# A change to a kernel

A Trainium2 kernel in Tile for eight cores. Each change is traced through the code before it is run; then its result is given, and at the end why.

## The inputs

From the reference program:

~~~python
kernel_name = 'mk_adj_resnorm_d1_adj_r2_9131c3'
_drawn_inputs = setup_float32
def setup_float32(seed: int=0):
    np.random.seed(seed)
    _w = jnp.asarray
    def _rec_inputs():
        import jax
        import jax.numpy as jnp
        _gk = jax.random.key(0)
        x = -0.0005963 + 1.001 * jax.random.normal(jax.random.fold_in(_gk, 1), (2048, 256), jnp.float32)
        _a = jax.random.bernoulli(jax.random.fold_in(_gk, 2), 0.00390625, (2048, 2048))
        _af = _a.astype(jnp.float32)
        adj = _af
        return (x, adj)
    x, adj = _rec_inputs()
    def _L0_gnn_setup():
        import jax, jax.numpy as jnp
        import numpy as np
        N = 3072
        D_IN = 256
        D_OUT = 256
        DENSITY = 0.005
        key = jax.random.key(0)
        ks = jax.random.split(key, 12)
        x = jax.random.normal(ks[0], (N, D_IN), dtype=jnp.float32)
        adj_a = (jax.random.uniform(ks[1], (N, N)) < DENSITY).astype(jnp.float32)
        adj_b = (jax.random.uniform(ks[2], (N, N)) < DENSITY).astype(jnp.float32)
        W_sa = jax.random.normal(ks[3], (D_IN, D_OUT), dtype=jnp.float32) * (1.414 / np.sqrt(D_IN + D_OUT))
        a_sa = jax.random.normal(ks[4], (1, 2 * D_OUT), dtype=jnp.float32) * (1.414 / np.sqrt(1 + 2 * D_OUT))
        stdv = 1.0 / np.sqrt(D_OUT)
        W_gcnb = jax.random.uniform(ks[5], (D_IN, D_OUT), minval=-stdv, maxval=stdv, dtype=jnp.float32)
        b_gcnb = jax.random.uniform(ks[6], (D_OUT,), minval=-stdv, maxval=stdv, dtype=jnp.float32)
        s = 1.0 / np.sqrt(2 * D_IN)
        Wa = jax.random.uniform(ks[7], (1, 2 * D_IN), minval=-s, maxval=s, dtype=jnp.float32)
        ba = jax.random.uniform(ks[8], (1,), minval=-s, maxval=s, dtype=jnp.float32)
        Wb = jax.random.uniform(ks[9], (1, 2 * D_IN), minval=-s, maxval=s, dtype=jnp.float32)
        bb = jax.random.uniform(ks[10], (1,), minval=-s, maxval=s, dtype=jnp.float32)
        return {'x': x, 'adj_a': adj_a, 'adj_b': adj_b, 'W_sa': W_sa, 'a_sa': a_sa, 'W_gcnb': W_gcnb, 'b_gcnb': b_gcnb, 'Wa': Wa, 'ba': ba, 'Wb': Wb, 'bb': bb}
    _L0_gnn_all = _L0_gnn_setup()
    _L0_gnn_in = {k: v for k, v in _L0_gnn_all.items() if k in ('W_sa', 'a_sa', 'W_gcnb', 'b_gcnb', 'Wa', 'ba', 'Wb', 'bb')}
    del _L0_gnn_all
    return {'x': x, 'adj': adj, 'L0_gnn_W_sa': _L0_gnn_in['W_sa'], 'L0_gnn_a_sa': _L0_gnn_in['a_sa'], 'L0_gnn_W_gcnb': _L0_gnn_in['W_gcnb'], 'L0_gnn_b_gcnb': _L0_gnn_in['b_gcnb'], 'L0_gnn_Wa': _L0_gnn_in['Wa'], 'L0_gnn_ba': _L0_gnn_in['ba'], 'L0_gnn_Wb': _L0_gnn_in['Wb'], 'L0_gnn_bb': _L0_gnn_in['bb']}
def setup_float32(seed=0):
    import zlib
    import numpy as np
    out = dict(_drawn_inputs(seed))
    spreads = {}
    factors = {'L0_gnn_a_sa': 2.762, 'L0_gnn_b_gcnb': 8.0, 'L0_gnn_Wa': 2.769}
    for name, (base, spread) in spreads.items():
        noise = np.random.default_rng([zlib.crc32(name.encode()), seed]).standard_normal(out[name].shape)
        drawn = base * np.exp(spread * noise) if base else spread * noise
        out[name] = jnp.asarray(drawn.astype(out[name].dtype))
    for name, factor in factors.items():
        out[name] = (out[name] * factor).astype(out[name].dtype)
    return out
def setup_inputs():
    return {k: jnp.asarray(v).astype(jnp.bfloat16) for k, v in setup_float32(0).items()}
~~~

## The kernel

This version passes the check below.

~~~python
import concourse.bass as bass
import concourse.tile as tile
from concourse import mybir
from concourse.libnrt import PhysicalAddress, get_dma_mask_from_physical, logical_to_physical_core_id
from concourse.masks import make_identity
F32 = mybir.dt.float32
BF = mybir.dt.bfloat16
ALU = mybir.AluOpType
ACTF = mybir.ActivationFunctionType
ENG = mybir.EngineType
GROUPS = [list(range(8))]
GS = 264
HS = 258
def input_shard_spec():
    return {
        "adj": (("core_a", "core_b", "hbm"), None),
        "x": (("core_a", "core_b", "hbm"), None),
    }
def kernel(tc, ins, outs):
    nc = tc.nc
    x, adj = ins["x"], ins["adj"]
    W, a = ins["L0_gnn_W_sa"], ins["L0_gnn_a_sa"]
    Wg, bg = ins["L0_gnn_W_gcnb"], ins["L0_gnn_b_gcnb"]
    Wa, ba, Wb, bb = ins["L0_gnn_Wa"], ins["L0_gnn_ba"], ins["L0_gnn_Wb"], ins["L0_gnn_bb"]
    out = outs[0]
    with (
        tc.sbuf_pool(name="const", bufs=1) as cp,
        tc.sbuf_pool(name="work", bufs=2) as wp,
        tc.psum_pool(name="ps_tr", bufs=2) as ptr,
        tc.psum_pool(name="ps_acc", bufs=1) as pacc,
        tc.manual_schedule(engines={ENG.PE, ENG.SP, ENG.Activation, ENG.DVE, ENG.Pool}),
    ):
        xo = cp.tile([128, 2, 256], BF, name="xo")
        W_sb = cp.tile([128, 2, 256], BF, name="W_sb")
        Wg_sb = cp.tile([128, 2, 256], BF, name="Wg_sb")
        adj_sb = [cp.tile([128, 2, 1024], BF, name=f"adj{t}") for t in range(2)]
        a_row = cp.tile([1, 512], BF, name="a_row")
        wrow = cp.tile([8, 128], BF, name="wrow")
        brow = cp.tile([1, 258], BF, name="brow")
        adj_v = adj.rearrange("(p t) (g j) -> t p g j", t=2, g=2)
        nc.sync.dma_start(out=xo[:], in_=x.rearrange("(p t) d -> p t d", t=2))
        nc.scalar.dma_start(out=a_row[:], in_=a[:, :])
        nc.sync.dma_start(out=W_sb[:], in_=W.rearrange("(k p) o -> p k o", p=128))
        nc.sync.dma_start(out=Wg_sb[:], in_=Wg.rearrange("(k p) o -> p k o", p=128))
        nc.sync.dma_start(out=adj_sb[0][:, 0], in_=adj_v[0][:, 0])
        for l, w in enumerate((Wa, Wb)):
            nc.sync.dma_start(out=wrow[4 * l : 4 * l + 4, :], in_=w.rearrange("o (h f) -> (o h) f", h=4))
        nc.sync.dma_start(out=adj_sb[0][:, 1], in_=adj_v[0][:, 1])
        nc.sync.dma_start(out=adj_sb[1][:], in_=adj_v[1])
        nc.sync.dma_start(out=brow[:, 0:256], in_=bg.rearrange("(o f) -> o f", o=1))
        nc.sync.dma_start(out=brow[:, 256:257], in_=ba.rearrange("(o f) -> o f", o=1))
        nc.sync.dma_start(out=brow[:, 257:258], in_=bb.rearrange("(o f) -> o f", o=1))
        wu = cp.tile([128, 512], BF, name="wu")
        nc.vector.memset(wu[:], 0.0)
        ones = cp.tile([1, 128], BF, name="ones")
        nc.vector.memset(ones[:], 1.0)
        mhalf = cp.tile([128, 1], F32, name="mhalf")
        nc.vector.memset(mhalf[:], -0.5)
        ident = cp.tile([128, 128], BF, name="ident")
        make_identity(nc, ident[:])
        warm = cp.tile([128, 1], F32, name="warm")
        nc.scalar.activation(out=warm[:], in_=mhalf[:], func=ACTF.Exp)
        my_g = [cp.tile([128, GS], BF, name=f"my_g{t}") for t in range(2)]
        my_h = [cp.tile([128, HS], BF, name=f"my_h{t}") for t in range(2)]
        all_g = [cp.tile([128, 8, GS], BF, name=f"all_g{t}") for t in range(2)]
        all_h = [cp.tile([128, 8, HS], BF, name=f"all_h{t}") for t in range(2)]
        y_all = [cp.tile([128, 8, 256], BF, name=f"y_all{t}") for t in range(2)]
        for t in range(2):
            nc.vector.memset(my_g[t][:, 256:GS], 0.0)
            nc.vector.memset(my_h[t][:, 256:HS], 0.0)
        for t in range(2):
            nc.gpsimd.memset(y_all[t][:], 0.0)
        wu_ps = pacc.tile([128, 512], F32, name="tps")
        for _ in range(5):
            nc.tensor.matmul(wu_ps[:], lhsT=wu[:, 0:128], rhs=wu[:], start=True, stop=True)
        with tc.collective(
            replica_groups=GROUPS,
            shared_outs=[t[:] for t in (*all_g, *all_h, *y_all)],
            sems=6,
        ) as cc:
            def spread(sem, every, mine):
                inc = cc.remote_dma_broadcast_einops(every, mine, remote_sem=cc.sems[sem], repeat="R p d -> S p R d")
                cc.wait_inc(cc.sems[sem], inc, acquire=[every])
            def to_rank0(sem, every):
                for arm in tc.SwitchCoreId([ENG.Pool]):
                    rank = arm.logical % 8
                    chip = arm.logical - rank
                    def phys(lg):
                        return logical_to_physical_core_id(lg, arm.node_id_4, trn_type="TRN2")
                    root = phys(chip)
                    if rank:
                        pa = PhysicalAddress.from_phys(root, node_id=arm.node_id_4)
                        cc.remote_dma(
                            every[:, rank, :], every[:, 0, :], remote_sem=cc.sems[sem], pid=pa.pnc, routing_id=pa.rid,
                            dma_engine_mask=get_dma_mask_from_physical(arm.pa.phys, root))
                    else:
                        inc = sum(get_dma_mask_from_physical(phys(chip + r), root).bit_count() for r in range(1, 8))
                        cc.wait_inc(cc.sems[sem], inc, acquire=[every[:]])
            xoT_ps = ptr.tile([128, 2, 2, 128], BF, name="aT_ps")
            xoT = cp.tile([128, 2, 2, 128], BF, name="xoT")
            for k in range(2):
                for t in range(2):
                    nc.tensor.transpose(xoT_ps[:, k, t, :], xo[:, t, k * 128 : (k + 1) * 128], ident[:])
            nc.scalar.copy(out=xoT[:, 0], in_=xoT_ps[:, 0])
            nc.vector.tensor_copy(out=xoT[:, 1], in_=xoT_ps[:, 1])
            aB = pacc.tile([128, 512], F32, name="misc")
            nc.tensor.matmul(aB[:], lhsT=ones[:], rhs=a_row[:], start=True, stop=True)
            w32 = cp.tile([128, 2, 2], F32, name="w32")
            junk = [cp.tile([128, 256], F32, name=f"junk{k}") for k in range(2)]
            def fold_a(l):
                for k in range(2):
                    nc.vector.scalar_tensor_tensor(
                        out=junk[k][:], in0=W_sb[:, k, :], scalar=1.0, in1=aB[:, l * 256 : (l + 1) * 256],
                        op0=ALU.mult, op1=ALU.mult, accum_out=w32[:, k, l : l + 1],
                    )
            fold_a(1)
            wr = cp.tile([128, 2, 1], BF, name="wr")
            nc.vector.tensor_copy(out=wr[:], in_=w32[:, :, 1:2])
            G = [pacc.tile([128, 260], F32, name=f"G{t}") for t in range(2)]
            U = [pacc.tile([128, 260], F32, name=f"U{t}") for t in range(2)]
            def own(ps, c, t, cols, first):
                n = cols.shape[-1]
                for k in range(2):
                    nc.tensor.matmul(ps[:, c : c + n], lhsT=xoT[:, k, t, :], rhs=cols[:, k, :],
                                     start=(first and k == 0), stop=(k == 1), skip_group_check=True)
            for t in range(2):
                own(U[t], 0, t, W_sb, True)
            for t in range(2):
                own(G[t], 0, t, Wg_sb, True)
            nc.scalar.copy(out=my_g[0][:, 0:256], in_=G[0][:, 0:256])
            for t in range(2):
                own(U[t], 256, t, wr, False)
            q = cp.tile([128, 2], F32, name="q")
            for t in range(2):
                nc.scalar.activation(out=q[:, t : t + 1], in_=U[t][:, 256:257], func=ACTF.Exp, scale=-0.01)
                hi = my_g[0][:, 260 + 2 * t : 261 + 2 * t]
                nc.vector.tensor_scalar(out=hi, in0=U[t][:, 256:257], scalar1=-0.99, scalar2=None, op0=ALU.mult)
                nc.vector.scalar_tensor_tensor(out=my_g[0][:, 261 + 2 * t : 262 + 2 * t], in0=U[t][:, 256:257],
                                               scalar=-0.99, in1=hi, op0=ALU.mult, op1=ALU.subtract)
            wT = pacc.tile([128, 2, 2, 2], BF, name="tps")
            cols = cp.tile([128, 2, 2, 2], BF, name="cols")
            nc.tensor.transpose(wT[:].rearrange("p l h k -> p (l h k)"), wrow[:], ident[0:8, 0:8])
            nc.vector.tensor_copy(out=cols[:].rearrange("p h k l -> p l h k"), in_=wT[:])
            for t in range(2):
                own(G[t], 256, t, cols[:, 0], False)
                nc.vector.tensor_copy(out=my_g[t][:, 256:258], in_=G[t][:, 256:258])
            spread(0, all_g[0][:], my_g[0][:])
            nc.vector.tensor_copy(out=my_g[1][:, 0:256], in_=G[1][:, 0:256])
            spread(1, all_g[1][:], my_g[1][:])
            nc.scalar.activation(out=my_h[0][:, 0:256], in_=U[0][:, 0:256], func=ACTF.Copy, scale=q[:, 0:1])
            nc.vector.tensor_copy(out=my_h[0][:, 256:257], in_=q[:, 0:1])
            spread(2, all_h[0][:], my_h[0][:])
            nc.vector.tensor_scalar(out=my_h[1][:, 0:256], in0=U[1][:, 0:256], scalar1=q[:, 1:2],
                                    scalar2=None, op0=ALU.mult)
            nc.vector.tensor_copy(out=my_h[1][:, 256:257], in_=q[:, 1:2])
            spread(3, all_h[1][:], my_h[1][:])
            aT = [[cp.tile([128, 4, 2, 128], BF, name=f"aT{b}{g}") for g in range(2)] for b in range(2)]
            E1 = [[cp.tile([128, 4, 2, 128], BF, name=f"E{b}{g}") for g in range(2)] for b in range(2)]
            eT = [[cp.tile([128, 4, 2, 128], BF, name=f"eT{b}{g}") for g in range(2)] for b in range(2)]
            def transposes(t, g):
                ps = ptr.tile([128, 2, 4, 128], BF, name="aT_ps")
                for b in range(2):
                    for r in range(4):
                        nc.tensor.transpose(
                            ps[:, b, r, :],
                            adj_sb[t][:, g, r * 256 : (r + 1) * 256].rearrange("p (q b) -> p b q", b=2)[:, b, :],
                            ident[:])
                nc.scalar.copy(out=aT[0][g][:, :, t, :], in_=ps[:, 0])
                nc.vector.tensor_copy(out=aT[1][g][:, :, t, :], in_=ps[:, 1])
            transposes(0, 0)
            fold_a(0)
            wlB = cp.tile([128, 2, 128], BF, name="wlB")
            nc.vector.tensor_copy(out=wlB[:], in_=w32[:, :, 0:1].to_broadcast([128, 2, 128]))
            transposes(0, 1)
            slB = pacc.tile([128, 260], F32, name="misc")
            for k in range(2):
                nc.tensor.matmul(slB[:, 0:256], lhsT=wlB[:, k], rhs=xoT[:, k].rearrange("p t i -> p (t i)"),
                                 start=(k == 0), stop=(k == 1), skip_group_check=True)
            for t in range(2):
                own(slB, 256 + t, t, wlB[:, :, 0:1], False)
            el = cp.tile([128, 2], F32, name="el")
            nc.scalar.activation(out=el[:], in_=slB[:, 256:258], func=ACTF.Exp, scale=0.01)
            eps = cp.tile([128, 2], F32, name="eps")
            nc.vector.tensor_scalar(out=eps[:], in0=el[:], scalar1=1e-5, scalar2=None, op0=ALU.mult)
            transposes(1, 0)
            transposes(1, 1)
            nb = cp.tile([128, 8, 2], F32, name="nb")
            parts = all_g[0][:, :, 260:264].rearrange("p r (b l) -> p l r b", l=2)
            nc.vector.tensor_tensor(out=nb[:], in0=parts[:, 0], in1=parts[:, 1], op=ALU.add)
            def weights(b, g):
                for r4 in range(4):
                    nc.scalar.activation(out=E1[b][g][:, r4].rearrange("p t i -> p (t i)"), in_=slB[:, 0:256],
                                         func=ACTF.Exp, scale=-0.99, bias=nb[:, g * 4 + r4, b : b + 1])
                nc.vector.scalar_tensor_tensor(out=eT[b][g][:], in0=aT[b][g][:], scalar=0.0, in1=E1[b][g][:],
                                               op0=ALU.not_equal, op1=ALU.min)
            Gs = [pacc.tile([128, 260], F32, name=f"G{t}") for t in range(2)]
            Us = [pacc.tile([128, 260], F32, name=f"U{t}") for t in range(2)]
            def mm(ps, w, v, n, t, b, g, first, last):
                for r4 in range(4):
                    nc.tensor.matmul(ps[:, 0:n], lhsT=w[b][g][:, r4, t, :], rhs=v[b][:, g * 4 + r4, 0:n],
                                     start=(first and r4 == 0), stop=(last and r4 == 3), skip_group_check=True)
            att = cp.tile([128, 2, 2], F32, name="att")
            iatt = cp.tile([128, 2, 2], F32, name="iatt")
            zg = [cp.tile([128, 256], F32, name=f"zg{t}") for t in range(2)]
            def gate():
                for t in range(2):
                    own(Gs[t], 256, t, cols[:, 1], False)
                    nc.tensor.matmul(Gs[t][:, 0:258], lhsT=ones[:], rhs=brow[:], start=False, stop=True, skip_group_check=True)
                    nc.scalar.activation(out=att[:, t], in_=Gs[t][:, 256:258], func=ACTF.Tanh, scale=0.5)
                nc.vector.tensor_scalar(out=att[:], in0=att[:], scalar1=0.5, scalar2=0.5, op0=ALU.mult, op1=ALU.add)
                nc.vector.tensor_scalar(out=iatt[:, 1], in0=att[:, :, 0], scalar1=1e-30, scalar2=None, op0=ALU.max)
                nc.vector.reciprocal(out=iatt[:, 0], in_=iatt[:, 1])
                nc.vector.tensor_tensor(out=iatt[:, 1], in0=iatt[:, 0], in1=eps[:], op=ALU.mult)
            hs = [slice(h * 128, (h + 1) * 128) for h in range(2)]
            z = [cp.tile([128, 256], F32, name=f"z{t}") for t in range(2)]
            th = [cp.tile([128, 256], F32, name=f"th{t}") for t in range(2)]
            y = [cp.tile([128, 256], F32, name=f"y{t}") for t in range(2)]
            rstd = [cp.tile([128, 1], F32, name=f"rstd{t}") for t in range(2)]
            mv = [cp.tile([128, 2], F32, name=f"mv{t}") for t in range(2)]
            def combine(t):
                den = wp.tile([128, 1], F32, name="den")
                nc.vector.tensor_scalar(out=den[:], in0=Us[t][:, 256:257], scalar1=iatt[:, 0, t : t + 1],
                                        scalar2=iatt[:, 1, t : t + 1], op0=ALU.mult, op1=ALU.add)
                c = wp.tile([128, 1], F32, name="c")
                nc.vector.reciprocal(out=c[:], in_=den[:])
                for s in hs:
                    nc.vector.scalar_tensor_tensor(out=z[t][:, s], in0=Us[t][:, s], scalar=c[:], in1=zg[t][:, s],
                                                   op0=ALU.mult, op1=ALU.add)
                    nc.scalar.activation(out=th[t][:, s], in_=z[t][:, s], func=ACTF.Tanh, scale=0.5)
            def moments(t):
                st = wp.tile([128, 2, 6], F32, name="st")
                for h, s in enumerate(hs):
                    nc.vector.scalar_tensor_tensor(out=y[t][:, s], in0=th[t][:, s], scalar=0.5, in1=xo[:, t, s],
                                                   op0=ALU.mult, op1=ALU.add)
                    nc.vector.bn_stats(out=st[:, h, :], in_=y[t][:, s])
                nc.vector.bn_aggr(out=mv[t][:], in_=st[:])
                ve = wp.tile([128, 1], F32, name="ve")
                nc.vector.tensor_scalar(out=ve[:], in0=mv[t][:, 1:2], scalar1=1e-5, scalar2=None, op0=ALU.add)
                nc.gpsimd.tensor_tensor(out=rstd[t][:], in0=ve[:], in1=mhalf[:], op=ALU.pow)
            def emit(t):
                nc.vector.tensor_scalar(out=y_all[t][:, 0, :], in0=y[t][:], scalar1=mv[t][:, 0:1], scalar2=rstd[t][:],
                                        op0=ALU.subtract, op1=ALU.mult)
                to_rank0(4 + t, y_all[t])
                nc.sync.dma_start(out=out.rearrange("(r p t) d -> t p r d", r=8, t=2)[t], in_=y_all[t][:])
            weights(0, 0)
            weights(0, 1)
            for b in range(2):
                for g in range(2):
                    for t in range(2):
                        mm(Gs[t], aT, all_g, 258, t, b, g, b == 0 and g == 0, False)
            weights(1, 0)
            gate()
            weights(1, 1)
            for t in range(2):
                nc.scalar.activation(out=zg[t][:], in_=Gs[t][:, 0:256], func=ACTF.Copy, scale=att[:, t, 1:2])
            for g in range(2):
                for t in range(2):
                    mm(Us[t], eT, all_h, 257, t, 0, g, g == 0, False)
            for t in range(2):
                for g in range(2):
                    mm(Us[t], eT, all_h, 257, t, 1, g, False, g == 1)
            combine(0)
            moments(0)
            combine(1)
            emit(0)
            moments(1)
            emit(1)
~~~

## The check

Each version is built for the chip and then run in the instruction-level simulator with its race detector on. The run must end, and the outputs must be finite and agree with the reference within bounds. A version can fail by a data race, a semaphore race, a deadlock, NaN or inf, wrong values, a read of memory that it has not written, or a refusal by the build. The simulator fills memory that was never written with NaN and refuses most reads of bytes that still belong to an earlier tile. Tile gives a tile its slot at its first write; tiles of one tag take their slots in the order in which the code first writes them, while other ready work may be reordered; a deadlock over slots is found when the kernel is built.

## Change 1, to the kernel above

~~~diff
--- before.py
+++ after.py
@@ -33,55 +33,56 @@
         xo = cp.tile([128, 2, 256], BF, name="xo")
         W_sb = cp.tile([128, 2, 256], BF, name="W_sb")
         Wg_sb = cp.tile([128, 2, 256], BF, name="Wg_sb")
-        adj_sb = [cp.tile([128, 2, 1024], BF, name=f"adj{t}") for t in range(2)]
+        adj_sb = [[cp.tile([128, 1024], BF, name=f"adj{t}{g}") for g in range(2)] for t in range(2)]
         a_row = cp.tile([1, 512], BF, name="a_row")
         wrow = cp.tile([8, 128], BF, name="wrow")
         brow = cp.tile([1, 258], BF, name="brow")
-        adj_v = adj.rearrange("(p t) (g j) -> t p g j", t=2, g=2)
+        adj_v = adj.rearrange("(p t) (g j) -> t g p j", t=2, g=2)
+        for l, w in enumerate((Wa, Wb)):
+            nc.gpsimd.dma_start(out=wrow[4 * l : 4 * l + 4, :], in_=w.rearrange("o (h f) -> (o h) f", h=4))
         nc.sync.dma_start(out=xo[:], in_=x.rearrange("(p t) d -> p t d", t=2))
         nc.scalar.dma_start(out=a_row[:], in_=a[:, :])
         nc.sync.dma_start(out=W_sb[:], in_=W.rearrange("(k p) o -> p k o", p=128))
         nc.sync.dma_start(out=Wg_sb[:], in_=Wg.rearrange("(k p) o -> p k o", p=128))
-        nc.sync.dma_start(out=adj_sb[0][:, 0], in_=adj_v[0][:, 0])
-        for l, w in enumerate((Wa, Wb)):
-            nc.sync.dma_start(out=wrow[4 * l : 4 * l + 4, :], in_=w.rearrange("o (h f) -> (o h) f", h=4))
-        nc.sync.dma_start(out=adj_sb[0][:, 1], in_=adj_v[0][:, 1])
-        nc.sync.dma_start(out=adj_sb[1][:], in_=adj_v[1])
+        for t, g in ((0, 0), (0, 1), (1, 0)):
+            nc.sync.dma_start(out=adj_sb[t][g][:], in_=adj_v[t, g])
         nc.sync.dma_start(out=brow[:, 0:256], in_=bg.rearrange("(o f) -> o f", o=1))
         nc.sync.dma_start(out=brow[:, 256:257], in_=ba.rearrange("(o f) -> o f", o=1))
         nc.sync.dma_start(out=brow[:, 257:258], in_=bb.rearrange("(o f) -> o f", o=1))
-        wu = cp.tile([128, 512], BF, name="wu")
+        nc.sync.dma_start(out=adj_sb[1][1][:], in_=adj_v[1, 1])
+        wu = cp.tile([128, 128], BF, name="wu")
         nc.vector.memset(wu[:], 0.0)
+        mhalf = cp.tile([128, 1], F32, name="mhalf")
+        nc.vector.memset(mhalf[:], -0.5)
         ones = cp.tile([1, 128], BF, name="ones")
         nc.vector.memset(ones[:], 1.0)
-        mhalf = cp.tile([128, 1], F32, name="mhalf")
-        nc.vector.memset(mhalf[:], -0.5)
         ident = cp.tile([128, 128], BF, name="ident")
         make_identity(nc, ident[:])
         warm = cp.tile([128, 1], F32, name="warm")
         nc.scalar.activation(out=warm[:], in_=mhalf[:], func=ACTF.Exp)
-        my_g = [cp.tile([128, GS], BF, name=f"my_g{t}") for t in range(2)]
-        my_h = [cp.tile([128, HS], BF, name=f"my_h{t}") for t in range(2)]
+        my_g = cp.tile([128, 2, GS], BF, name="my_g")
+        my_h = cp.tile([128, 2, HS], BF, name="my_h")
         all_g = [cp.tile([128, 8, GS], BF, name=f"all_g{t}") for t in range(2)]
         all_h = [cp.tile([128, 8, HS], BF, name=f"all_h{t}") for t in range(2)]
-        y_all = [cp.tile([128, 8, 256], BF, name=f"y_all{t}") for t in range(2)]
+        y_all = [[cp.tile([128, 4, 256], BF, name=f"y_all{t}{h}") for h in range(2)] for t in range(2)]
+        nc.vector.memset(my_g[:, :, 256:GS], 0.0)
+        nc.vector.memset(my_h[:, :, 256:HS], 0.0)
         for t in range(2):
-            nc.vector.memset(my_g[t][:, 256:GS], 0.0)
-            nc.vector.memset(my_h[t][:, 256:HS], 0.0)
-        for t in range(2):
-            nc.gpsimd.memset(y_all[t][:], 0.0)
-        wu_ps = pacc.tile([128, 512], F32, name="tps")
-        for _ in range(5):
-            nc.tensor.matmul(wu_ps[:], lhsT=wu[:, 0:128], rhs=wu[:], start=True, stop=True)
+            for h in range(2):
+                nc.vector.memset(y_all[t][h][:], 0.0)
+        wu_ps = pacc.tile([128, 128], F32, name="tps")
+        for _ in range(18):
+            nc.tensor.matmul(wu_ps[:], lhsT=wu[:], rhs=wu[:], start=True, stop=True)
         with tc.collective(
             replica_groups=GROUPS,
-            shared_outs=[t[:] for t in (*all_g, *all_h, *y_all)],
-            sems=6,
+            shared_outs=[t[:] for t in (*all_g, *all_h, *y_all[0], *y_all[1])],
+            sems=8,
         ) as cc:
             def spread(sem, every, mine):
                 inc = cc.remote_dma_broadcast_einops(every, mine, remote_sem=cc.sems[sem], repeat="R p d -> S p R d")
                 cc.wait_inc(cc.sems[sem], inc, acquire=[every])
-            def to_rank0(sem, every):
+            def to_rank0(t):
+                mine = y_all[t][0][:, 0, :]
                 for arm in tc.SwitchCoreId([ENG.Pool]):
                     rank = arm.logical % 8
                     chip = arm.logical - rank
@@ -91,20 +92,21 @@
                     if rank:
                         pa = PhysicalAddress.from_phys(root, node_id=arm.node_id_4)
                         cc.remote_dma(
-                            every[:, rank, :], every[:, 0, :], remote_sem=cc.sems[sem], pid=pa.pnc, routing_id=pa.rid,
-                            dma_engine_mask=get_dma_mask_from_physical(arm.pa.phys, root))
+                            y_all[t][rank // 4][:, rank % 4, :], mine, remote_sem=cc.sems[4 + 2 * t + rank // 4],
+                            pid=pa.pnc, routing_id=pa.rid, dma_engine_mask=get_dma_mask_from_physical(arm.pa.phys, root))
                     else:
-                        inc = sum(get_dma_mask_from_physical(phys(chip + r), root).bit_count() for r in range(1, 8))
-                        cc.wait_inc(cc.sems[sem], inc, acquire=[every[:]])
+                        for h, senders in enumerate((range(1, 4), range(4, 8))):
+                            inc = sum(get_dma_mask_from_physical(phys(chip + r), root).bit_count() for r in senders)
+                            cc.wait_inc(cc.sems[4 + 2 * t + h], inc, acquire=[y_all[t][h][:]])
+            aB = pacc.tile([128, 512], F32, name="misc")
             xoT_ps = ptr.tile([128, 2, 2, 128], BF, name="aT_ps")
             xoT = cp.tile([128, 2, 2, 128], BF, name="xoT")
             for k in range(2):
                 for t in range(2):
                     nc.tensor.transpose(xoT_ps[:, k, t, :], xo[:, t, k * 128 : (k + 1) * 128], ident[:])
+            nc.tensor.matmul(aB[:], lhsT=ones[:], rhs=a_row[:], start=True, stop=True)
             nc.scalar.copy(out=xoT[:, 0], in_=xoT_ps[:, 0])
             nc.vector.tensor_copy(out=xoT[:, 1], in_=xoT_ps[:, 1])
-            aB = pacc.tile([128, 512], F32, name="misc")
-            nc.tensor.matmul(aB[:], lhsT=ones[:], rhs=a_row[:], start=True, stop=True)
             w32 = cp.tile([128, 2, 2], F32, name="w32")
             junk = [cp.tile([128, 256], F32, name=f"junk{k}") for k in range(2)]
             def fold_a(l):
@@ -114,79 +116,74 @@
                         op0=ALU.mult, op1=ALU.mult, accum_out=w32[:, k, l : l + 1],
                     )
             fold_a(1)
-            wr = cp.tile([128, 2, 1], BF, name="wr")
-            nc.vector.tensor_copy(out=wr[:], in_=w32[:, :, 1:2])
+            cols = cp.tile([128, 2, 2, 3], BF, name="cols")
+            nc.vector.tensor_copy(out=cols[:, 0, :, 2:3], in_=w32[:, :, 1:2])
             G = [pacc.tile([128, 260], F32, name=f"G{t}") for t in range(2)]
             U = [pacc.tile([128, 260], F32, name=f"U{t}") for t in range(2)]
-            def own(ps, c, t, cols, first):
-                n = cols.shape[-1]
+            def own(ps, t, cols, first=True):
                 for k in range(2):
-                    nc.tensor.matmul(ps[:, c : c + n], lhsT=xoT[:, k, t, :], rhs=cols[:, k, :],
+                    nc.tensor.matmul(ps, lhsT=xoT[:, k, t, :], rhs=cols[:, k, :],
                                      start=(first and k == 0), stop=(k == 1), skip_group_check=True)
             for t in range(2):
-                own(U[t], 0, t, W_sb, True)
-            for t in range(2):
-                own(G[t], 0, t, Wg_sb, True)
-            nc.scalar.copy(out=my_g[0][:, 0:256], in_=G[0][:, 0:256])
-            for t in range(2):
-                own(U[t], 256, t, wr, False)
-            q = cp.tile([128, 2], F32, name="q")
-            for t in range(2):
-                nc.scalar.activation(out=q[:, t : t + 1], in_=U[t][:, 256:257], func=ACTF.Exp, scale=-0.01)
-                hi = my_g[0][:, 260 + 2 * t : 261 + 2 * t]
-                nc.vector.tensor_scalar(out=hi, in0=U[t][:, 256:257], scalar1=-0.99, scalar2=None, op0=ALU.mult)
-                nc.vector.scalar_tensor_tensor(out=my_g[0][:, 261 + 2 * t : 262 + 2 * t], in0=U[t][:, 256:257],
-                                               scalar=-0.99, in1=hi, op0=ALU.mult, op1=ALU.subtract)
+                own(U[t][:, 0:256], t, W_sb)
+            for t in range(2):
+                own(G[t][:, 0:256], t, Wg_sb)
+            nc.scalar.copy(out=my_g[:, 0, 0:256], in_=G[0][:, 0:256])
             wT = pacc.tile([128, 2, 2, 2], BF, name="tps")
-            cols = cp.tile([128, 2, 2, 2], BF, name="cols")
             nc.tensor.transpose(wT[:].rearrange("p l h k -> p (l h k)"), wrow[:], ident[0:8, 0:8])
-            nc.vector.tensor_copy(out=cols[:].rearrange("p h k l -> p l h k"), in_=wT[:])
-            for t in range(2):
-                own(G[t], 256, t, cols[:, 0], False)
-                nc.vector.tensor_copy(out=my_g[t][:, 256:258], in_=G[t][:, 256:258])
-            spread(0, all_g[0][:], my_g[0][:])
-            nc.vector.tensor_copy(out=my_g[1][:, 0:256], in_=G[1][:, 0:256])
-            spread(1, all_g[1][:], my_g[1][:])
-            nc.scalar.activation(out=my_h[0][:, 0:256], in_=U[0][:, 0:256], func=ACTF.Copy, scale=q[:, 0:1])
-            nc.vector.tensor_copy(out=my_h[0][:, 256:257], in_=q[:, 0:1])
-            spread(2, all_h[0][:], my_h[0][:])
-            nc.vector.tensor_scalar(out=my_h[1][:, 0:256], in0=U[1][:, 0:256], scalar1=q[:, 1:2],
-                                    scalar2=None, op0=ALU.mult)
-            nc.vector.tensor_copy(out=my_h[1][:, 256:257], in_=q[:, 1:2])
-            spread(3, all_h[1][:], my_h[1][:])
+            nc.vector.tensor_copy(out=cols[:, :, :, 0:2].rearrange("p h k l -> p l h k"), in_=wT[:])
+            rows = ptr.tile([128, 2, 3], F32, name="aT_ps")
+            for t in range(2):
+                own(rows[:, t], t, cols[:, 0], first=(t == 0))
+            q = cp.tile([128, 2, 1], F32, name="q")
+            nc.scalar.activation(out=q[:], in_=rows[:, :, 2:3], func=ACTF.Exp, scale=-0.01)
+            parts = my_g[:, 0, 260:264].rearrange("p (b l) -> p l b", l=2)
+            sr = rows[:, :, 2:3].rearrange("p t o -> p (t o)")
+            nc.vector.tensor_scalar(out=parts[:, 0], in0=sr, scalar1=-0.99, scalar2=None, op0=ALU.mult)
+            nc.vector.tensor_copy(out=my_g[:, :, 256:258], in_=rows[:, :, 0:2])
+            nc.vector.scalar_tensor_tensor(out=parts[:, 1], in0=sr, scalar=-0.99, in1=parts[:, 0],
+                                           op0=ALU.mult, op1=ALU.subtract)
+            spread(0, all_g[0][:], my_g[:, 0])
+            nc.vector.tensor_copy(out=my_g[:, 1, 0:256], in_=G[1][:, 0:256])
+            spread(1, all_g[1][:], my_g[:, 1])
             aT = [[cp.tile([128, 4, 2, 128], BF, name=f"aT{b}{g}") for g in range(2)] for b in range(2)]
             E1 = [[cp.tile([128, 4, 2, 128], BF, name=f"E{b}{g}") for g in range(2)] for b in range(2)]
             eT = [[cp.tile([128, 4, 2, 128], BF, name=f"eT{b}{g}") for g in range(2)] for b in range(2)]
-            def transposes(t, g):
+            def transposes(t, g, copy0):
                 ps = ptr.tile([128, 2, 4, 128], BF, name="aT_ps")
                 for b in range(2):
                     for r in range(4):
                         nc.tensor.transpose(
                             ps[:, b, r, :],
-                            adj_sb[t][:, g, r * 256 : (r + 1) * 256].rearrange("p (q b) -> p b q", b=2)[:, b, :],
+                            adj_sb[t][g][:, r * 256 : (r + 1) * 256].rearrange("p (q b) -> p b q", b=2)[:, b, :],
                             ident[:])
-                nc.scalar.copy(out=aT[0][g][:, :, t, :], in_=ps[:, 0])
+                copy0(out=aT[0][g][:, :, t, :], in_=ps[:, 0])
                 nc.vector.tensor_copy(out=aT[1][g][:, :, t, :], in_=ps[:, 1])
-            transposes(0, 0)
             fold_a(0)
             wlB = cp.tile([128, 2, 128], BF, name="wlB")
             nc.vector.tensor_copy(out=wlB[:], in_=w32[:, :, 0:1].to_broadcast([128, 2, 128]))
-            transposes(0, 1)
+            transposes(0, 0, nc.scalar.copy)
             slB = pacc.tile([128, 260], F32, name="misc")
             for k in range(2):
                 nc.tensor.matmul(slB[:, 0:256], lhsT=wlB[:, k], rhs=xoT[:, k].rearrange("p t i -> p (t i)"),
                                  start=(k == 0), stop=(k == 1), skip_group_check=True)
             for t in range(2):
-                own(slB, 256 + t, t, wlB[:, :, 0:1], False)
+                own(slB[:, 256 + t : 257 + t], t, wlB[:, :, 0:1], False)
+            transposes(0, 1, nc.scalar.copy)
+            nc.scalar.activation(out=my_h[:, 0, 0:256], in_=U[0][:, 0:256], func=ACTF.Copy, scale=q[:, 0])
+            nc.vector.tensor_copy(out=my_h[:, :, 256:257], in_=q[:])
+            spread(2, all_h[0][:], my_h[:, 0])
+            nc.vector.tensor_scalar(out=my_h[:, 1, 0:256], in0=U[1][:, 0:256], scalar1=q[:, 1],
+                                    scalar2=None, op0=ALU.mult)
+            spread(3, all_h[1][:], my_h[:, 1])
             el = cp.tile([128, 2], F32, name="el")
             nc.scalar.activation(out=el[:], in_=slB[:, 256:258], func=ACTF.Exp, scale=0.01)
+            transposes(1, 0, nc.scalar.copy)
             eps = cp.tile([128, 2], F32, name="eps")
             nc.vector.tensor_scalar(out=eps[:], in0=el[:], scalar1=1e-5, scalar2=None, op0=ALU.mult)
-            transposes(1, 0)
-            transposes(1, 1)
             nb = cp.tile([128, 8, 2], F32, name="nb")
-            parts = all_g[0][:, :, 260:264].rearrange("p r (b l) -> p l r b", l=2)
-            nc.vector.tensor_tensor(out=nb[:], in0=parts[:, 0], in1=parts[:, 1], op=ALU.add)
+            every = all_g[0][:, :, 260:264].rearrange("p r (b l) -> p l r b", l=2)
+            nc.vector.tensor_tensor(out=nb[:], in0=every[:, 0], in1=every[:, 1], op=ALU.add)
             def weights(b, g):
                 for r4 in range(4):
                     nc.scalar.activation(out=E1[b][g][:, r4].rearrange("p t i -> p (t i)"), in_=slB[:, 0:256],
@@ -195,73 +192,82 @@
                                                op0=ALU.not_equal, op1=ALU.min)
             Gs = [pacc.tile([128, 260], F32, name=f"G{t}") for t in range(2)]
             Us = [pacc.tile([128, 260], F32, name=f"U{t}") for t in range(2)]
-            def mm(ps, w, v, n, t, b, g, first, last):
+            begun = set()
+            def mm(ps, w, v, n, t, b, g, last=False):
                 for r4 in range(4):
-                    nc.tensor.matmul(ps[:, 0:n], lhsT=w[b][g][:, r4, t, :], rhs=v[b][:, g * 4 + r4, 0:n],
-                                     start=(first and r4 == 0), stop=(last and r4 == 3), skip_group_check=True)
+                    nc.tensor.matmul(ps[t][:, 0:n], lhsT=w[b][g][:, r4, t, :], rhs=v[b][:, g * 4 + r4, 0:n],
+                                     start=(id(ps), t) not in begun, stop=(last and r4 == 3), skip_group_check=True)
+                    begun.add((id(ps), t))
+            def agg(t, b, g):
+                mm(Gs, aT, all_g, 258, t, b, g)
+            def attend(t, b, g, last=False):
+                mm(Us, eT, all_h, 257, t, b, g, last)
             att = cp.tile([128, 2, 2], F32, name="att")
             iatt = cp.tile([128, 2, 2], F32, name="iatt")
             zg = [cp.tile([128, 256], F32, name=f"zg{t}") for t in range(2)]
             def gate():
                 for t in range(2):
-                    own(Gs[t], 256, t, cols[:, 1], False)
+                    own(Gs[t][:, 256:258], t, cols[:, 1, :, 0:2], False)
                     nc.tensor.matmul(Gs[t][:, 0:258], lhsT=ones[:], rhs=brow[:], start=False, stop=True, skip_group_check=True)
                     nc.scalar.activation(out=att[:, t], in_=Gs[t][:, 256:258], func=ACTF.Tanh, scale=0.5)
                 nc.vector.tensor_scalar(out=att[:], in0=att[:], scalar1=0.5, scalar2=0.5, op0=ALU.mult, op1=ALU.add)
                 nc.vector.tensor_scalar(out=iatt[:, 1], in0=att[:, :, 0], scalar1=1e-30, scalar2=None, op0=ALU.max)
                 nc.vector.reciprocal(out=iatt[:, 0], in_=iatt[:, 1])
                 nc.vector.tensor_tensor(out=iatt[:, 1], in0=iatt[:, 0], in1=eps[:], op=ALU.mult)
-            hs = [slice(h * 128, (h + 1) * 128) for h in range(2)]
             z = [cp.tile([128, 256], F32, name=f"z{t}") for t in range(2)]
             th = [cp.tile([128, 256], F32, name=f"th{t}") for t in range(2)]
             y = [cp.tile([128, 256], F32, name=f"y{t}") for t in range(2)]
-            rstd = [cp.tile([128, 1], F32, name=f"rstd{t}") for t in range(2)]
-            mv = [cp.tile([128, 2], F32, name=f"mv{t}") for t in range(2)]
-            def combine(t):
+            def finish(t):
                 den = wp.tile([128, 1], F32, name="den")
                 nc.vector.tensor_scalar(out=den[:], in0=Us[t][:, 256:257], scalar1=iatt[:, 0, t : t + 1],
                                         scalar2=iatt[:, 1, t : t + 1], op0=ALU.mult, op1=ALU.add)
                 c = wp.tile([128, 1], F32, name="c")
                 nc.vector.reciprocal(out=c[:], in_=den[:])
+                st = wp.tile([128, 2, 6], F32, name="st")
+                hs = [slice(h * 128, (h + 1) * 128) for h in range(2)]
                 for s in hs:
                     nc.vector.scalar_tensor_tensor(out=z[t][:, s], in0=Us[t][:, s], scalar=c[:], in1=zg[t][:, s],
                                                    op0=ALU.mult, op1=ALU.add)
                     nc.scalar.activation(out=th[t][:, s], in_=z[t][:, s], func=ACTF.Tanh, scale=0.5)
-            def moments(t):
-                st = wp.tile([128, 2, 6], F32, name="st")
-                for h, s in enumerate(hs):
+                for s in hs:
                     nc.vector.scalar_tensor_tensor(out=y[t][:, s], in0=th[t][:, s], scalar=0.5, in1=xo[:, t, s],
                                                    op0=ALU.mult, op1=ALU.add)
+                for h, s in enumerate(hs):
                     nc.vector.bn_stats(out=st[:, h, :], in_=y[t][:, s])
-                nc.vector.bn_aggr(out=mv[t][:], in_=st[:])
+                mv = wp.tile([128, 2], F32, name="mv")
+                nc.vector.bn_aggr(out=mv[:], in_=st[:])
                 ve = wp.tile([128, 1], F32, name="ve")
-                nc.vector.tensor_scalar(out=ve[:], in0=mv[t][:, 1:2], scalar1=1e-5, scalar2=None, op0=ALU.add)
-                nc.gpsimd.tensor_tensor(out=rstd[t][:], in0=ve[:], in1=mhalf[:], op=ALU.pow)
-            def emit(t):
-                nc.vector.tensor_scalar(out=y_all[t][:, 0, :], in0=y[t][:], scalar1=mv[t][:, 0:1], scalar2=rstd[t][:],
+                nc.vector.tensor_scalar(out=ve[:], in0=mv[:, 1:2], scalar1=1e-5, scalar2=None, op0=ALU.add)
+                rstd = wp.tile([128, 1], F32, name="rstd")
+                nc.gpsimd.tensor_tensor(out=rstd[:], in0=ve[:], in1=mhalf[:], op=ALU.pow)
+                nc.gpsimd.tensor_scalar(out=y_all[t][0][:, 0, :], in0=y[t][:], scalar1=mv[:, 0:1], scalar2=rstd[:],
                                         op0=ALU.subtract, op1=ALU.mult)
-                to_rank0(4 + t, y_all[t])
-                nc.sync.dma_start(out=out.rearrange("(r p t) d -> t p r d", r=8, t=2)[t], in_=y_all[t][:])
+                to_rank0(t)
+                ov = out.rearrange("(h r p t) d -> t h p r d", h=2, r=4, t=2)
+                for h in range(2):
+                    nc.sync.dma_start(out=ov[t, h], in_=y_all[t][h][:])
             weights(0, 0)
             weights(0, 1)
-            for b in range(2):
+            agg(0, 0, 0)
+            agg(0, 0, 1)
+            agg(1, 0, 0)
+            transposes(1, 1, nc.vector.tensor_copy)
+            agg(1, 0, 1)
+            for t in range(2):
                 for g in range(2):
-                    for t in range(2):
-                        mm(Gs[t], aT, all_g, 258, t, b, g, b == 0 and g == 0, False)
+                    agg(t, 1, g)
             weights(1, 0)
             gate()
             weights(1, 1)
             for t in range(2):
                 nc.scalar.activation(out=zg[t][:], in_=Gs[t][:, 0:256], func=ACTF.Copy, scale=att[:, t, 1:2])
-            for g in range(2):
-                for t in range(2):
-                    mm(Us[t], eT, all_h, 257, t, 0, g, g == 0, False)
-            for t in range(2):
-                for g in range(2):
-                    mm(Us[t], eT, all_h, 257, t, 1, g, False, g == 1)
-            combine(0)
-            moments(0)
-            combine(1)
-            emit(0)
-            moments(1)
-            emit(1)
+            attend(0, 0, 0)
+            attend(0, 0, 1)
+            attend(1, 0, 0)
+            attend(0, 1, 0)
+            attend(0, 1, 1, True)
+            attend(1, 0, 1)
+            attend(1, 1, 0)
+            attend(1, 1, 1, True)
+            finish(0)
+            finish(1)
~~~

### Trace

1. Diff in order.
 - Loads: `adj_sb` becomes four [128,1024] tiles; `wrow` moves to the Pool queue; `adj_sb[1][1]` loads last.
 - Constants: `wu` narrows to 128 columns; `my_g`, `my_h` become single [128,2,*] tiles; each `y_all[t]` splits into two [128,4,256] halves, zeroed on DVE.
 - Warm-up: 18 matmuls of 128 columns in tag `tps`.
 - Collective: `sems=8`; `to_rank0` uses semaphores 4+2t+h.
 - `aB` moves ahead of the transposes (tag `misc`).
 - `wr` is replaced by column 2 of `cols` [128,2,2,3]; `own` takes a sliced AP.
 - `rows`, F32 [128,2,3], is a new user of PSUM tag `aT_ps`; `q`, the score parts and `my_g[:, :, 256:258]` come from it.
 - `transposes` gets `copy0`; the `my_h` work moves after `transposes(0, 1)`.
 - `mm` derives its start flag from `begun`; `agg` and `attend` are added.
 - Tail: `finish` merges the old stages, the final scaling moves to Pool, and the output goes out in halves. `transposes(1, 1)` moves below the `weights(0, *)` calls and three `agg` calls.

2. Loads. `adj_v` is now (t, g, p, j), so `adj_v[t, g]` is [128,1024], matching each tile. The pairs (0,0), (0,1), (1,0) are in the loop and (1,1) follows `brow`, so all four are loaded. The transpose reads `adj_sb[t][g][:, r*256:(r+1)*256]`; r=3 ends at 1024, in bounds.

3. PSUM space. `ptr` has one tag with 2 buffers: 2 banks. `pacc` has `tps`, `misc`, `G0`, `G1`, `U0`, `U1`: 6 banks. That makes 8 of 8. `rows` takes 24 bytes per partition in a slot sized for 2048. No new tag exceeds the bank count.

4. Do the `aT_ps` slots cycle without a deadlock? First writes: `xoT_ps` slot 0, `rows` slot 1, (0,0) slot 0, (0,1) slot 1, (1,0) slot 0, (1,1) slot 1. (0,1) must wait for the readers of `rows`: the `q` activation, the two DVE score ops and the `my_g[:, :, 256:258]` copy. All of them are coded before `transposes(0, 0)`, and none needs a later PE instruction. Slot 0 for (0,0) waits for the two `xoT` copies, coded earlier still. No cycle.

5. Does `rows` accumulate correctly? At t=0, k=0 the start flag clears the written bits of the whole bank and writes columns 0:3; k=1 adds. At t=1, k=0 has no start flag; columns 3:6 have clear bits, so it overwrites, and k=1 adds. The Trainium skill's PSUM page states that a matmul without the first flag overwrites where the bit is clear. `cols[:, 0]` is complete before this: column 2 from `w32`, columns 0:2 from `wT`, whose rearrangement (p l h k) matches. Closed by `first=(t == 0)`.

6. Score parts. `parts[:, 0]` picks columns 260 and 262, `parts[:, 1]` picks 261 and 263, the same placement as the former 260+2t and 261+2t. The columns 258:260 are zeroed by the memset of `256:GS`. Each DVE op has one PSUM input (`sr`) with the other in SBUF. `spread(0)` follows all of these writers and the scalar copy of columns 0:256.

7. Moved `my_h` work: `U[0]`, `U[1]` are last read here, and `Us` is first written in `attend`, later. `G` is last read by the `my_g` copies, before `agg`. `aB` is last read by `fold_a(0)`, before `slB` is first written. `q[:, 0]` and `q[:, 1]` are [128,1], legal as scalars. Column 257 of `my_h` comes from the memset.

8. Semaphores. Spread uses 0 to 3; the last step uses 4,5 for t=0 and 6,7 for t=1, below 8. Rank 3 sends to half 0, index 3, semaphore 4; rank 4 sends to half 1, index 0, semaphore 5. The root sums senders 1..3 and 4..7 separately, so each wait counts just its own half. Sources are `y_all[t][0][:, 0, :]`, and the root's slot 0 receives nothing remote.

9. Start flags. `begun` keys on `(id(ps), t)`; `Gs` and `Us` are live distinct lists, so ids do not repeat. `agg(0,0,0)` r4=0 starts `Gs[0]`; `agg(1,0,0)` starts `Gs[1]`; everything later into `Gs` accumulates. `gate` adds into columns 256:258 with start False, on bits already set. `attend` closes each t at `attend(t,1,1,True)`.

10. Now the moved `transposes(1, 1)`. What does it write? `copy0(out=aT[0][g][:, :, t, :])` and the DVE copy to `aT[1][g][:, :, t, :]` with t=1, g=1: the t=1 halves of `aT[0][1]` and `aT[1][1]`. Each `aT` tile is [128,4,2,128] bf16, so that is a stride of 512 bytes per r4 and 256 bytes written, 1024 bytes of 2048 per partition.

11. Who reads those before the new position? Before it stand `weights(0, 0)`, `weights(0, 1)`, `agg(0,0,0)`, `agg(0,0,1)`, `agg(1,0,0)`.
 - `agg(0,0,1)` reads `aT[0][1][:, r4, 0, :]`, the t=0 half, written by `transposes(0, 1)`.
 - `agg(1,0,0)` reads `aT[0][0][:, r4, 1, :]`, written by `transposes(1, 0)`.
 - `weights(0, 0)` reads all of `aT[0][0]`, both halves written.
 - `weights(0, 1)` issues `out=eT[b][g][:], in0=aT[b][g][:], scalar=0.0, in1=E1[b][g][:]` with b=0, g=1. That is the whole of `aT[0][1]`, the t=1 half included.

12. Could that half have another writer? `aT[0][1]` is written only by `transposes(0, 1)` (t=0) and `transposes(1, 1)` (t=1); no memset touches it. Could Tile delay the read until the copy? Dependencies follow the code's order: the later copy becomes a write after this read, and waits for it. Both are on DVE, which `manual_schedule` lists, and the copy (`nc.vector.tensor_copy`) is coded after the read. So the read of 1024 bytes per partition happens before any write, on every schedule. In the earlier version `transposes(1, 1)` stood ahead of `weights`.

13. How does it show? `aT` is in a bufs=1 pool with its own names, so the bytes have no earlier tile and hold the NaN fill. If execution went on, `not_equal` of NaN with 0.0 would yield 1 and `min` with `E1` would give finite weights, making every column of that quarter an edge in `attend(1, 0, 1)`: wrong values. The root event is still the unwritten read itself, which comes first.

14. Remaining places. `weights(1, 0)` and `weights(1, 1)` stand after `transposes(1, 1)` and see full tiles. `finish` writes `z`, `th`, `y`, `mv`, `rstd` before each use. Pool's `tensor_scalar` has only SBUF operands, so the Pool restriction on PSUM is kept. The output view (t, h, p, r, d) matches [128,4,256].

15. Weighing: one fault, certain on every schedule: DVE in `weights(0, 1)` is due to read the t=1 half of `aT[0][1]` before `transposes(1, 1)` writes it. No race arises because the order is fixed, only wrong. The forecast is a read of never-written memory; finite wrong values would be the fallback if that read went unnoticed.

Verdict before the run: it reads memory that it has not written, or goes out of bounds (chance of passing: 3 in 100).

### Result

The version read memory that it had not written, or went out of bounds.

~~~text
concourse.bass_interp.WorkerFailure: Worker process crashed during simulation: 1 (exit code 1), 2 (exit code 1), 3 (exit code 1), 4 (exit code 1), 5 (exit code 1), 6 (exit code 1), 7 (exit code 1), 8 (exit code 1)
Worker 1 raised RuntimeError: Attempt to read data for sbuf tensor aT01_231 (id: 38) accessed memory that's partially uninitialized
(The other workers' errors are in this exception's `raised`, and on stderr.)
~~~

## Trying a fix

Step 12 of the trace found this fault. The message's tensor aT01_231 is the tile aT01, that is `aT[0][1]`; its partially uninitialized part is the t=1 half that step 12 describes. All eight workers crashed, but the printed text is worker 1's.

~~~diff
--- before.py
+++ after.py
@@ -248,9 +248,9 @@
                     nc.sync.dma_start(out=ov[t, h], in_=y_all[t][h][:])
             weights(0, 0)
-            weights(0, 1)
             agg(0, 0, 0)
             agg(0, 0, 1)
             agg(1, 0, 0)
             transposes(1, 1, nc.vector.tensor_copy)
+            weights(0, 1)
             agg(1, 0, 1)
             for t in range(2):
~~~

Both halves of `aT[0][1]` are now written before `weights(0, 1)` reads it, and `transposes(1, 1)` keeps its late place. The three `agg` calls it now follows use neither `E1` nor `eT`, and `eT[0][1]` is still ready before `attend`. Tile count and slot order are unchanged, and the moved `weights(0, 1)` uses no tile whose slot a later tile takes, so no new cycle over slots arises. The remaining risk is a fault in the collective or tail, which the early crash would have hidden. Chance of passing: 89 in 100.

The patched version passed the check.

The run confirms that the move cures the fault. It was not run on a chip. `transposes(1, 1, nc.vector.tensor_copy)` keeps its late place. The single DVE operation that builds `eT[0][1]` now follows the t=1 copy, as it did in the kernel before the change. No other printed read of an `aT` tile precedes the writers of the part that it reads, so no other place needs mending.

## Why change 1 failed

Dependencies follow code order. A copy coded after a whole-tile read is ordered behind that read, so no wait can supply the data. The rule comes from the code's order, and the run with the read moved agrees with it. In the kernel before the change, all four `transposes` calls stood ahead of `weights`.

A chip would be harmed (not run): `eT[0][1]` for t=1 would be built from leftover SBUF bytes instead of the adjacency mask, and `attend(1, 0, 1)` would consume it.

The trace in hindsight. The forecast was right, and steps 10 to 12 decided it.

Step 13 is unsupported in "making every column of that quarter an edge": that follows only for NaN fill under an assumed NaN compare, and the run stopped at the read, so no such result was shown.

The patched version retains the `rows` accumulation, slot cycle, split semaphores and Pool scaling of steps 4 to 8 and 14, and it passed the check with them.

To carry over. When a producer call is moved later, list every tile slice it writes and check each reader now above it, especially one that reads the whole tile while neighbouring readers use only a slice.
